# A change to a kernel

A Trainium2 kernel in raw Bass. Each change is traced through the code before it is run; then its result is given, and at the end why.

## The inputs

From the reference program:

~~~python
kernel_name = 'mk_recurrent_d1_jaxref_r8_2b962f'
~~~

The reference program's inputs, by name, type and shape:

~~~text
L0_attn_x: float32 [16, 256, 128]
L0_attn_wq: float32 [32, 4, 4]
L0_attn_wk: float32 [32, 4, 4]
L0_attn_wv: float32 [32, 4, 4]
L0_attn_wi: float32 [4, 384]
L0_attn_bi: float32 [4]
L0_attn_wf: float32 [4, 384]
L0_attn_bf: float32 [4]
L0_attn_ln_w: float32 [128]
L0_ffn_router_w: float32 [128, 8]
L0_ffn_router_b: float32 [8]
L0_ffn_w1: float32 [8, 128, 1024]
L0_ffn_b1: float32 [8, 1024]
L0_ffn_w2: float32 [8, 512, 128]
L0_ffn_b2: float32 [8, 128]
~~~

## The kernel

This version passes the check below. Parts that the changes do not touch are left out, as marked.

~~~python
import itertools
from contextlib import ExitStack
import concourse.bass as bass
from concourse import mybir
F32 = mybir.dt.float32
F32R = mybir.dt.float32r
BF16 = mybir.dt.bfloat16
I32 = mybir.dt.int32
ALU = mybir.AluOpType
ACT = mybir.ActivationFunctionType
AX = mybir.AxisListType
P = 128
def mlstm_moe_block(nc, x, wq, wk, wv, wi, bi, wf, bf, ln_w, router_w, router_b, w1, b1, w2, b2, out):
    B, S, D = x.shape
    NTOK = B * S
    T = NTOK // P
    NH = bi.shape[0]
    DH = D // NH
    DA = DH + 1
    E = w1.shape[0]
    H2 = w1.shape[2]
    HID = H2 // 2
    HC = HID // P
    R = B * NH
    NBLK = T + E - 1
    NX = 4
    CH = 3
    DW = D + 1
    assert NBLK % CH == 0 and S == 2 * P and D == P and R == 64
    NCH = NBLK // CH
    XG = 8
    TG = T // XG
    NV = (T + 2) // 3
    DVE_VL = (3, 5, 7, 8, 10)
    GS = 8
    FORGET = 3
    PICK_BANK = (2, 3, 3, 4)
    PICK_COL = (0, 0, S, 0)
    NBS = B // 4
    RIGHTS = {0: ((1, 0), (1, 1)), 1: ((1, 2), (1, 3))}
    RIGHTS.update({b: ((2 + (b - 2) // 4, (b - 2) % 4),) for b in range(2, 4 * (NBS - 1) - 2)})
    NEG = -1.0e30
    GROUPS = [(0, 4), (4, 4), (8, 4), (12, 4)]
    NPC = 8
    TP = T // NPC
    NSTEPS = 25
    GAMMA_AT = (9, 18, 27, 34)
    SCAT_AT = [t * 14 // T for t in range(T)]
    GT = 8
    EPS_LN = 1e-5
    EPS_N = 1e-8
    NL = E + 2 * NH
    VL = D + NL
    BIG = 3.0e38
    xs_dram = nc.dram_tensor("xs_sorted", (NBLK * P, DW), F32).ap()
    y_dram = nc.dram_tensor("y_tokens", (NTOK, D), F32).ap()
    nrow_dram = nc.dram_tensor("negated_rows", (E, H2), F32).ap()
# ... lines 58 to 61 left out
    with ctx:
        def sb(name, shape, dt=F32):
            return ctx.enter_context(nc.sbuf_tensor(name, shape, dt))
        def sem(name):
            return ctx.enter_context(nc.semaphore(name))
# ... lines 67 to 74 left out
        xsT = sb("xsT", [P, 2, D])
        w2_sb = sb("w2_sb", [P, E * HC * D])
        xs_sb = sb("xs_sb", [P, NX, CH, DW])
        ident = sb("ident", [P, P])
# ... lines 79 to 81 left out
        zeros = sb("zeros", [P, S])
# ... lines 83 to 96 left out
        NR = 64
# ... lines 98 to 106 left out
        rmax = sb("rmax", [P, T])
        oh = sb("oh", [P, E, T], BF16)
        ohc = sb("ohc", [P, E * T + 1], BF16)
        rank = sb("rank", [P, E * T + E + 1])
        pos3 = sb("pos3", [P, E, T])
        ecount_i = sb("ecount_i", [P, E], I32)
        epad_i = sb("epad_i", [P, E], I32)
        epad = sb("epad", [P, E])
        eend = sb("eend", [P, E])
        edelta = sb("edelta", [P, E])
        posf = sb("posf", [P, T])
        pos = sb("pos", [P, T], I32)
# ... lines 119 to 126 left out
        left = sb("left", [P, 4, S], BF16)
        sel = sb("sel", [P, NBS, S], BF16)
        lmask = sb("lmask", [P, 2, 4])
# ... lines 130 to 137 left out
        q_all = x_sb[:, :, :].rearrange("p t d -> p (t d)")
# ... lines 139 to 162 left out
        head_bank = ctx.enter_context(nc.psum_tensor("head_bank", [P, NH, 512], F32))
        bank = [ctx.enter_context(nc.psum_tensor(f"bank{i}", [P, 512], F32)) for i in (0, 1, 6, 7)]
        bank[2:2] = [head_bank[:, h, :] for h in range(NH)]
        xT_bank = [bank[i] for i in (0, 1, 6, 7)]
        NQA = 6
        s_x = [sem(f"s_x{i}") for i in range(XG)]
        s_small = sem("s_small")
        s_const = sem("s_const")
# ... lines 171 to 198 left out
        s_dm = sem("s_dm")
        s_sc = sem("s_sc")
        s_cm = sem("s_cm")
        s_o = sem("s_o")
        s_oe = sem("s_oe")
        s_xs = [sem(f"s_xs{i}") for i in range(NX)]
        s_xsp = sem("s_xsp")
        s_xse = sem("s_xse")
# ... lines 207 to 247 left out
        s_pick = sem("s_pick")
        s_picked = sem("s_picked")
        s_seld = sem("s_seld")
        s_qed = sem("s_qed")
        s_lf1 = sem("s_lf1")
        s_sel = sem("s_sel")
        s_rank = sem("s_rank")
# ... lines 255 to 259 left out
        s_pz = sem("s_pz")
        s_q = sem("s_q")
        s_qe = sem("s_qe")
# ... lines 263 to 271 left out
        s_xone = sem("s_xone")
        s_xr = sem("s_xr")
        s_gamma = sem("s_gamma")
        NSMALL = 7
# ... lines 276 to 348 left out
            def normalised(g):
                pool.wait_ge(s_rsq, g + 1)
                for t in (GS * g + 3, GS * g + 6, GS * g + 7):
                    pool.tensor_scalar(xn[:, t, :], x_sb[:, t, :], rstd[:, t:t + 1], nmr[:, t:t + 1],
                                       ALU.mult, ALU.add).then_inc(s_xnp, 1)
# ... lines 354 to 417 left out
        def _(act):
# ... lines 419 to 424 left out
            def rsqrt_start(g):
                gt = slice(GS * g, GS * (g + 1))
                act.wait_ge(s_var, g + 1)
                act.activation(ra[:, gt], veps[:, gt], ACT.Sqrt).then_inc(s_y0, 1)
            def normalised(g):
                act.wait_ge(s_rsq, g + 1)
                for t in (GS * g + 1, GS * g + 2, GS * g + 5):
                    act.activation(xn[:, t, :], x_sb[:, t, :], ACT.Identity, scale=rstd[:, t:t + 1],
                                   bias=nmr[:, t:t + 1]).then_inc(s_xna, 1)
            def xT_copy(q):
                act.wait_ge(s_xT, q + 1)
                act.activation(xnT[:, q * 512:(q + 1) * 512], xT_bank[q % 4][:, :], ACT.Copy).then_inc(s_xTe, 1)
            def evac_vl(c):
                n = min(3, T - 3 * c)
                act.wait_ge(s_vl, c + 1)
                src = bank[2 + c % 4][:, 0:n * VL].rearrange("p (t c) -> p t c", c=VL)
                act.activation(lgt[:, 3 * c:3 * c + n, :], src[:, :, D:VL], ACT.Copy)
                act.activation(u_all[:, 3 * c:3 * c + n, :, 1:DH],
                               src[:, :, 0:D].rearrange("p t (h d) -> p t h d", h=NH)[:, :, :, 0:DH - 1], ACT.Copy).then_inc(s_vla, 1)
# ... lines 444 to 476 left out
            def evac_q(c):
                act.wait_ge(s_q, c + 1)
                act.activation(q_all[:, c * 512:(c + 1) * 512], xT_bank[c % 4][:, :], ACT.Copy).then_inc(s_qe, 1)
            act.wait_ge(s_f, 1)
            act.activation(f_abs, f_tok, ACT.Abs).then_inc(s_e, 1)
# ... lines 482 to 487 left out
            act.wait_ge(s_gg2, 1)
            act.activation(gs[:, 0, :], bank[5][0:R, 0:S], ACT.Copy).then_inc(s_gs, 1)
            act.wait_ge(s_grest, 1)
            act.activation(gs[:, 1, :], grest, ACT.Copy).then_inc(s_gs, 1)
            evac_q(4)
            evac_q(5)
            def pick_copy(j, n):
                act.wait_ge(s_picked, j + 1)
                act.activation(sel[:, j:j + n, :].rearrange("p j s -> p (j s)"), bank[2 + j][:, 0:n * S], ACT.Copy).then_inc(s_sel, 1)
            def right_rows(j, h):
                act.activation(right[:, h, j, :], sel[:, j, :], ACT.Identity, scale=rmask[:, 0, h:h + 1],
                               bias=rmask[:, 1, h:h + 1]).then_inc(s_rt, 1)
# ... lines 500 to 502 left out
            right_rows(0, 2)
            right_rows(0, 3)
            pick_copy(1, 2)
            act.wait_ge(s_sel, 2)
            def forget_row():
                act.wait_ge(s_fd, 1)
                act.activation(fdiff, fdiff, ACT.Exp).then_inc(s_flr, 1)
            def decay(b, m):
                act.wait_ge(s_ld, 3 * b + m + 1)
                if b >= 2:
                    act.wait_ge(s_cm, 2 * (b - 1))
                act.activation(dm[:, b % 2, :, m, :], bank[(3 * b + m) % 2][:, :].rearrange("p (h t) -> p h t", h=NH),
                               ACT.Exp).then_inc(s_dm, 1)
            def evac_u(b):
                act.wait_ge(s_ut, b + 1)
                if b >= 1:
                    act.wait_ge(s_o, b)
                act.activation(uTs[:, :], bank[6][:, 0:S], ACT.Copy).then_inc(s_ute, 1)
            def outputs(b):
                act.wait_ge(s_o, b + 1)
                if b == FORGET:
                    act.activation(tm[:, :, :], bank[7][:, 3 * P:3 * P + 2 * R].rearrange("p (k r) -> p k r", k=2), ACT.Copy).then_inc(s_tm, 1)
                act.activation(u_all[:, 2 * b:2 * b + 2, :, 0:DH],
                               bank[7][:, 0:2 * D].rearrange("p (k h d) -> p k h d", k=2, h=NH), ACT.Copy).then_inc(s_oe, 1)
            def copy_w(j):
                e = act.value_load(bexp_i[0:1, j:j + 1], min_val=0, max_val=E - 1)
                if j >= 3:
                    act.wait_ge(s_h, j - 2)
                act.activation(wc[:, j % 3, HID:H2], w1_sb[:, bass.ds(e, 1), HID:H2], ACT.Copy).then_inc(s_wc, 1)
            def evac_xs(j):
                act.wait_ge(s_xsp, j + 1)
                if j >= 2:
                    act.wait_ge(s_h, j - 1)
                act.activation(xsT[0:P - 1, j % 2, :], bank[4 if j else 0][0:P - 1, 0:P], ACT.Copy).then_inc(s_xse, 1)
            def gate(j):
                act.wait_ge(s_hg, j + 1)
                if j >= 2:
                    act.wait_ge(s_uu, j - 1)
                act.activation(sg[:, j % 2, :, :].rearrange("p c t -> p (c t)"), bank[2 * (j % 2) + 1][:, :],
                               ACT.Sigmoid).then_inc(s_th, 1)
            for b in range(2):
                for m in range(3):
                    decay(b, m)
            for b in range(B):
                if b == B - 1:
                    act.wait_ge(s_cm, 2 * (B - 1))
                    gate(0)
                if b + 2 < B:
                    decay(b + 2, 0)
                evac_u(b)
                if b + 2 < B:
                    decay(b + 2, 1)
                    decay(b + 2, 2)
                outputs(b)
                if b == 0:
                    act.wait_ge(s_seld, 1)
                for j, h in RIGHTS.get(b, ()):
                    right_rows(j, h)
                if b == 1:
                    forget_row()
                if b == B - 2:
                    act.wait_ge(s_xone, 1)
                    evac_xs(0)
                    act.preload_act_table_set("sigmoid_and_others")
                if b == B - 4:
                    act.wait_ge(s_sub, 16 * E)
                    act.wait_ge(s_b1, 16)
                    act.wait_ge(s_bexp, 1)
                    copy_w(0)
                if b == B - 3:
                    copy_w(1)
            for j in range(NBLK + 2):
                if j + 1 < NBLK:
                    evac_xs(j + 1)
                if 1 <= j < NBLK - 1:
                    copy_w(j + 1)
                if 1 <= j < NBLK:
                    gate(j)
                if j >= 2:
                    act.wait_ge(s_yb, j - 1)
                    if j >= 4:
                        act.wait_ge(s_ye, j - 3)
                    act.activation(sy[:, j % 2, :], yb[:, j % 2, :], ACT.Sigmoid).then_inc(s_sy, 1)
            for g in range(NPC):
                act.wait_ge(s_sum, g + 1)
                act.activation(yg[:, g * TP:(g + 1) * TP, :], bank[g][:, :].rearrange("p (t d) -> p t d", d=D), ACT.Copy).then_inc(s_fina, 1)
        @block.vector
        def _(dve):
            chain = [0]
            def link(ins, fill=None):
                chain[0] += 1
                ins.then_inc(s_chain, 1)
                if fill:
                    nxt = next(fill, None)
                    if nxt is not None:
                        chain[0] += 1
                        nxt.then_inc(s_chain, 1)
                dve.wait_ge(s_chain, chain[0])
            def rsqrt_steps(v, n):
                a, b, y, y2 = ra[:, 0:n], rb_[:, 0:n], ry[:, 0:n], ry2[:, 0:n]
                yield dve.tensor_scalar(a.bitcast(I32), v.bitcast(I32), 1, None, ALU.logical_shift_right)
                yield dve.tensor_scalar(y.bitcast(I32), a.bitcast(I32), -1.0, float(0x5F3759DF), ALU.mult, ALU.add)
                for _ in range(3):
                    yield dve.tensor_tensor(a, y, y, ALU.mult)
                    yield dve.scalar_tensor_tensor(b, a, -0.5, v, ALU.mult, ALU.mult)
                    yield dve.scalar_tensor_tensor(y2, b, 1.5, y, ALU.add, ALU.mult)
                    y, y2 = y2, y
                return y
            def stats_of(g, t0, t1):
                for t in range(GS * g + t0, GS * g + t1):
                    if t % TG == 0:
                        dve.wait_ge(s_x[t // TG], 16)
                    last = dve.bn_stats(stats[:, t, :], x_sb[:, t, :])
                return last
            def variance(g):
                gt = slice(GS * g, GS * (g + 1))
                for t in range(GS * g, GS * (g + 1)):
                    last = dve.bn_aggr(mv[:, t, :], stats[:, t, :])
                link(last)
                dve.tensor_scalar(veps[:, gt], mv[:, gt, 1], EPS_LN, None, ALU.add).then_inc(s_var, 1)
            def newton(g):
                gt = slice(GS * g, GS * (g + 1))
                dve.wait_ge(s_var, g + 1)
                dve.wait_ge(s_y0, g + 1)
                link(dve.reciprocal(ry[:, gt], ra[:, gt]))
                link(dve.tensor_tensor(rb_[:, gt], ry[:, gt], ry[:, gt], ALU.mult))
                link(dve.scalar_tensor_tensor(ry2[:, gt], rb_[:, gt], -0.5, veps[:, gt], ALU.mult, ALU.mult))
                link(dve.scalar_tensor_tensor(rstd[:, gt], ry2[:, gt], 1.5, ry[:, gt], ALU.add, ALU.mult))
                dve.scalar_tensor_tensor(nmr[:, gt], mv[:, gt, 0], -1.0, rstd[:, gt], ALU.mult, ALU.mult).then_inc(s_rsq, 1)
                dve.wait_ge(s_rsq, g + 1)
            def normalised(g):
                for t in (GS * g, GS * g + 4):
                    dve.tensor_scalar(xn[:, t, :], x_sb[:, t, :], rstd[:, t:t + 1], nmr[:, t:t + 1],
                                      ALU.mult, ALU.add).then_inc(s_xn, 1)
            def evac_vl(c):
                n = min(3, T - 3 * c)
                dve.wait_ge(s_vl, c + 1)
                src = bank[2 + c % 4][:, 0:n * VL].rearrange("p (t c) -> p t c", c=VL)
                dve.tensor_copy(lgt[:, 3 * c:3 * c + n, :], src[:, :, D:VL])
                dve.tensor_copy(u_all[:, 3 * c:3 * c + n, :, 1:DH],
                                src[:, :, 0:D].rearrange("p t (h d) -> p t h d", h=NH)[:, :, :, 0:DH - 1]).then_inc(s_vld, 1)
            dve.memset(b2_sb[:, :, :], 0.0).then_inc(s_pz, 1)
            dve.memset(dflat[:, 1536:2304], 0.0).then_inc(s_pz, 1)
            dve.memset(ohc[:, 0:1], 0.0).then_inc(s_pz, 1)
            for g in range(T // GS):
                if g >= 1:
                    link(stats_of(g, GS // 2, GS))
                else:
# ... lines 651 to 661 left out
            for x in range(2):
                dve.tensor_reduce(rmask[:, 1 - x, :], cells[:, :, 3 * x:3 * x + 3, :].rearrange("p i g h -> p h i g"), AX.XY, ALU.add).then_inc(s_ind, 1)
                dve.tensor_reduce(lmask[:, x, :], cells[:, :, 3 * x:3 * x + 3, :], AX.XY, ALU.add).then_inc(s_ind, 1)
            evac_vl(7)
            evac_vl(8)
# ... lines 667 to 677 left out
            def route():
                yield dve.tensor_tensor(lg[:, :, :], lgt[:, :, 0:E], rb_sb[:, 0:E].unsqueeze(1).to_broadcast([P, T, E]), ALU.add)
                yield dve.tensor_reduce(rmax[:, :], lg[:, :, :], AX.X, ALU.max)
                yield dve.tensor_tensor(r1[:, :, :], lg[:, :, :], rmax[:, :].unsqueeze(2).to_broadcast([P, T, E]), ALU.is_equal)
                yield dve.tensor_tensor(lg[:, :, :], r1[:, :, :], desc8[:, :].unsqueeze(1).to_broadcast([P, T, E]), ALU.mult)
                yield dve.tensor_reduce(rmax[:, :], lg[:, :, :], AX.X, ALU.max)
# ... lines 684 to 701 left out
            dve.wait_ge(s_ns, 1)
            dve.scalar_tensor_tensor(nrest, mm, -1.0, ns[:, 0, :], ALU.mult, ALU.subtract).then_inc(s_nrest, 1)
            dve.wait_ge(s_gs, 1)
            dve.tensor_tensor(grest, bank[5][0:R, 0:S], gs[:, 0, :], ALU.subtract).then_inc(s_grest, 1)
            dve.wait_ge(s_nrest, 1)
            dve.tensor_copy(ns[:, 1, :], nrest).then_inc(s_ns, 1)
            dve.wait_ge(s_ns, 2)
            dve.tensor_tensor(ns[:, 2, :], nrest, ns[:, 1, :], ALU.subtract).then_inc(s_ns, 1)
            dve.wait_ge(s_gs, 2)
            dve.wait_ge(s_grest, 1)
            dve.tensor_tensor(gs[:, 2, :], grest, gs[:, 1, :], ALU.subtract).then_inc(s_gs, 1)
            dve.tensor_tensor(oh[:, :, :], rmax[:, :].unsqueeze(1).to_broadcast([P, E, T]),
                              desc8[:, :].unsqueeze(2).to_broadcast([P, E, T]), ALU.is_equal).then_inc(s_oh, 1)
            dve.wait_ge(s_oh, 1)
            dve.wait_ge(s_pz, 3)
            dve.tensor_tensor_scan(ohc[:, 1:E * T + 1], oh[:, :, :].rearrange("p e t -> p (e t)"),
                                   zeros[:, 0:E * T], 0.0, ALU.add, ALU.add).then_inc(s_ohc, 1)
            dve.wait_ge(s_ind, 4)
            dve.wait_ge(s_sel, 1)
            dve.tensor_scalar(left[:, 0, :], sel[:, 0, :], lmask[:, 0, 0:1], lmask[:, 1, 0:1], ALU.mult, ALU.add).then_inc(s_lfd, 1)
            for h in range(2):
                dve.tensor_scalar(right[:, h, 0, :], sel[:, 0, :], rmask[:, 0, h:h + 1], rmask[:, 1, h:h + 1],
                                  ALU.mult, ALU.add).then_inc(s_rtd, 1)
            dve.wait_ge(s_cs, 1)
            dve.wait_ge(s_mm, 1)
            dve.tensor_tensor(fdiff, bank[5][R:P, 0:S], mm, ALU.subtract).then_inc(s_fd, 1)
            dve.wait_ge(s_picked, 3)
            dve.tensor_copy(sel[:, 3, :], bank[4][:, 0:S]).then_inc(s_seld, 1)
            dve.tensor_scalar(left[:, 1, :], sel[:, 0, :], lmask[:, 0, 1:2], lmask[:, 1, 1:2], ALU.mult, ALU.add).then_inc(s_lf1, 1)
            def evac_q(c):
                dve.wait_ge(s_q, c + 1)
                dve.tensor_copy(q_all[:, c * 512:(c + 1) * 512], xT_bank[c % 4][:, :]).then_inc(s_qed, 1)
            dve.wait_ge(s_cnt, 1)
            dve.tensor_copy(rank[:, :], bank[7][:, 0:E * T + E + 1]).then_inc(s_rank, 1)
            evac_q(NQA)
            upto = rank[:, E * T:E * T + E + 1]
            dve.wait_ge(s_rank, 1)
            link(dve.scalar_tensor_tensor(ecount_i[:, :], upto[:, 1:E + 1], float(P - 1), upto[:, 0:E], ALU.add, ALU.subtract))
            link(dve.tensor_scalar(epad_i[:, :], ecount_i[:, :], 7, 7, ALU.logical_shift_right, ALU.logical_shift_left))
            link(dve.tensor_copy(epad[:, :], epad_i[:, :]))
            link(dve.tensor_tensor_scan(eend[:, :], epad[:, :], zeros[:, 0:E], 0.0, ALU.add, ALU.add))
            link(dve.tensor_tensor(edelta[:, :], eend[:, :], epad[:, :], ALU.subtract))
            link(dve.tensor_tensor(edelta[:, :], edelta[:, :], upto[:, 0:E], ALU.subtract))
            def positions():
                yield dve.tensor_tensor(pos3[:, :, :], rank[:, 0:E * T].rearrange("p (e t) -> p e t", e=E),
                                        edelta[:, :].unsqueeze(2).to_broadcast([P, E, T]), ALU.add)
                yield dve.tensor_tensor(pos3[:, :, :], pos3[:, :, :], oh[:, :, :], ALU.mult)
                yield dve.tensor_reduce(posf[:, :], pos3[:, :, :].rearrange("p e t -> p t e"), AX.X, ALU.add)
                dve.tensor_copy(pos[:, :], posf[:, :]).then_inc(s_pos, 1)
            def experts_of_blocks():
                yield dve.tensor_tensor(bcmp[:, :, :], blk_start[:, :].unsqueeze(2).to_broadcast([P, NBLK, E]),
                                        eend[:, :].unsqueeze(1).to_broadcast([P, NBLK, E]), ALU.is_ge)
                yield dve.tensor_reduce(bexp[:, :], bcmp[:, :, :], AX.X, ALU.add)
                yield dve.tensor_scalar(bexp[:, :], bexp[:, :], float(E - 1), None, ALU.min)
                dve.tensor_copy(bexp_i[:, :], bexp[:, :]).then_inc(s_bexp, 1)
                yield dve.tensor_tensor(vend[:, :], edelta[:, :], upto[:, 1:E + 1], ALU.add)
                yield dve.tensor_tensor(bcmp[:, :, :], blk_pos[:, :].unsqueeze(2).to_broadcast([P, NBLK, E]),
                                        vend[:, :].unsqueeze(1).to_broadcast([P, NBLK, E]), ALU.is_ge)
                yield dve.tensor_reduce(past[:, :], bcmp[:, :, :], AX.X, ALU.add)
                yield dve.tensor_tensor(past[:, :], past[:, :], bexp[:, :], ALU.subtract)
                yield dve.tensor_scalar(past_i[:, :], past[:, :], float(NTOK), None, ALU.mult)
            def copy_w(j):
                e = dve.value_load(bexp_i[0:1, j:j + 1], min_val=0, max_val=E - 1)
                if j >= 3:
                    dve.wait_ge(s_h, j - 2)
                dve.tensor_copy(wc[:, j % 3, 0:HID], w1_sb[:, bass.ds(e, 1), 0:HID]).then_inc(s_wv, 1)
            def weigh(b):
                dve.wait_ge(s_sc, b + 1)
                if b >= 2:
                    dve.wait_ge(s_ut, b - 1)
                for m0, m1 in ((0, 2), (2, 3)):
                    dve.wait_ge(s_dm, 3 * b + m1)
                    dve.tensor_tensor(cm[:, b % 2, :, m0:m1, :], dm[:, b % 2, :, m0:m1, :],
                                      head_bank[:, :, m0 * P:m1 * P].rearrange("p h (m t) -> p h m t", t=P), ALU.mult).then_inc(s_cm, 1)
            def left_rows(b):
                if b >= 4:
                    dve.wait_ge(s_ld, 3 * (b - 3))
                dve.tensor_scalar(left[:, b % 4, :], sel[:, b // 4, :], lmask[:, 0, b % 4:b % 4 + 1],
                                  lmask[:, 1, b % 4:b % 4 + 1], ALU.mult, ALU.add).then_inc(s_lf, 1)
            def last_columns(b):
                dve.wait_ge(s_oe, b + 2)
                rows = u_all[:, 2 * b:2 * b + 4, :, :]
                dve.tensor_reduce(rows[:, :, :, DH], rows[:, :, :, 1:DH], AX.X, ALU.add).then_inc(s_lc, 1)
            def attention():
                blocks = experts_of_blocks()
                for place in positions():
                    link(place)
                left_rows(2)
                for b in range(B):
                    weigh(b)
                    if b == 0:
                        evac_q(NQA + 1)
                    if b == 0:
                        dve.wait_ge(s_sel, 2)
                        dve.wait_ge(s_seld, 1)
                    if b + 3 < B:
                        left_rows(b + 3)
# ... lines 799 to 805 left out
                        dve.wait_ge(s_sub, 16 * E)
                        dve.wait_ge(s_b1, 16)
                        copy_w(0)
                    if b == B - 3:
                        copy_w(1)
                product(0)
                last_columns(B - 2)
            def normalise(g):
                b0, nb = GROUPS[g]
                nt = 2 * nb
                n = nt * NH
                uv = u_all[:, 2 * b0:2 * b0 + nt, :, 1:DA]
                rs = u_all[:, 2 * b0:2 * b0 + nt, :, 0]
                dve.wait_ge(s_lc, (b0 + nb) // 2)
                sq = sqs[g % 2]
                halves = [(i * nt // 2, (i + 1) * nt // 2) for i in range(2)]
                if g >= 2:
                    dve.wait_ge(s_gam, g - 1)
                for a, b in halves:
                    yield dve.tensor_tensor(sq[:, a:b, :, :], uv[:, a:b, :, :], uv[:, a:b, :, :], ALU.mult)
                for a, b in halves:
                    yield dve.tensor_reduce(ssum[:, a * NH:b * NH], sq[:, a:b, :, :], AX.X, ALU.add)
                dve.wait_ge(s_tm, 1)
                d4 = den[:, 0:n].rearrange("p (b k h) -> p b k h", k=2, h=NH)
                yield dve.scalar_tensor_tensor(den[:, 0:n].rearrange("p (t h) -> p t h", h=NH), rs, -1.0, rs, ALU.mult, ALU.max)
                yield dve.tensor_tensor(d4, d4, tm[:, :, :].rearrange("p k (h b) -> p b k h", h=NH)[:, b0:b0 + nb, :, :], ALU.max)
                yield dve.tensor_scalar(den[:, 0:n], den[:, 0:n], EPS_N, None, ALU.add)
                yield dve.reciprocal(rden[:, 0:n], den[:, 0:n])
                yield dve.scalar_tensor_tensor(ssum[:, 0:n], ssum[:, 0:n], 1.0 / DH, rden[:, 0:n], ALU.mult, ALU.mult)
                yield dve.tensor_tensor(ssum[:, 0:n], ssum[:, 0:n], rden[:, 0:n], ALU.mult)
                yield dve.tensor_scalar(veps[:, 0:n], ssum[:, 0:n], EPS_LN, None, ALU.add)
                y = yield from rsqrt_steps(veps[:, 0:n], n)
                yield dve.tensor_tensor(coef[:, 0:n], y, rden[:, 0:n], ALU.mult)
                for a, b in halves:
                    yield dve.tensor_tensor(sq[:, a:b, :, :], uv[:, a:b, :, :],
                                            coef[:, a * NH:b * NH].rearrange("p (t h) -> p t h", h=NH).unsqueeze(3).to_broadcast([P, b - a, NH, DH]),
                                            ALU.mult)
            def normalise_all(groups):
                for g in groups:
                    yield from normalise(g)
            def step(steps, count=1):
                for _ in range(count):
                    dve.wait_ge(s_norm, norms[0])
                    ins = next(steps, None)
                    if ins is None:
                        return False
                    norms[0] += 1
                    ins.then_inc(s_norm, 1)
                return True
            norms = [0]
            def finish():
                for g in range(NPC):
                    ts = slice(g * TP, (g + 1) * TP)
                    y = yg[:, ts, :]
                    hd = "p t (h d) -> p t h d"
                    dve.wait_ge(s_yg[g], 16)
                    dve.wait_ge(s_gam, len(GROUPS))
                    dve.tensor_tensor(y.rearrange(hd, h=NH), y.rearrange(hd, h=NH), u_all[:, ts, :, 1:DA],
                                      ALU.mult).then_inc(s_prod, 1)
            def product(j):
                dve.wait_ge(s_th, j + 1)
                dve.wait_ge(s_h, j + 1)
                if j >= 2:
                    dve.wait_ge(s_yp, j - 1)
                flat = "p c t -> p (c t)"
                dve.tensor_tensor(uT[:, j % 2, :, :].rearrange(flat), bank[2 * (j % 2)][:, :], sg[:, j % 2, :, :].rearrange(flat),
                                  ALU.mult).then_inc(s_uu, 1)
            def add_bias(j):
                e = dve.value_load(bexp_i[0:1, j:j + 1], min_val=0, max_val=E - 1)
                dve.wait_ge(s_yp, j + 1)
                if j >= 2:
                    dve.wait_ge(s_ye, j - 1)
                dve.tensor_tensor(yb[:, j % 2, :].unsqueeze(1), bank[6 + j % 2][:, 0:D].unsqueeze(1), b2_sb[:, bass.ds(e, 1), :], ALU.add).then_inc(s_yb, 1)
            def silu(j):
                dve.wait_ge(s_yb, j + 1)
                dve.wait_ge(s_sy, j + 1)
                c = j // CH - 2
                if c >= 0 and j % CH == 0:
                    dve.wait_ge(s_yst[c % NX], 16 * CH * (c // NX + 1))
                dve.tensor_tensor(ys_sb[:, (j // CH) % 2, j % CH, :], sy[:, j % 2, :], yb[:, j % 2, :], ALU.mult).then_inc(s_ye, 1)
            def token_index(c):
                dve.wait_ge(s_xs[c % NX], 16 * (c // NX + 1))
                dve.tensor_tensor(idx[:, CH * c:CH * (c + 1)], xs_sb[:, c % NX, :, D].bitcast(I32), past_i[:, CH * c:CH * (c + 1)],
                                  ALU.bitwise_or).then_inc(s_idx, 1)
            attention()
            dve.wait_ge(s_w2, 32)
            normals = normalise_all(range(len(GROUPS)))
            for j in range(NBLK + 2):
                if 1 <= j < NBLK - 1:
                    copy_w(j + 1)
                    step(normals)
                if 1 <= j < NBLK:
                    product(j)
                    step(normals)
                if j % CH == 1 and j < NBLK:
                    token_index(j // CH)
                if 1 <= j <= NBLK:
# ... lines 903 to 910 left out
        def _(pe):
            def keep_warm(n, b):
                for _ in range(n):
                    pe.matmul(bank[b][:, 0:S], zeros[:, 0:P], zeros[:, :], start=True, stop=True)
            def transposes(q):
                if q >= 4:
                    pe.wait_ge(s_xTe, q - 3)
                if q in (2, 4):
                    keep_warm(1, (0, 1, 6, 7)[q % 4])
                pe.wait_ge(s_xn, q + 1)
                pe.wait_ge(s_xna, 3 * (q // 2) + (3 if q % 2 else 2))
                pe.wait_ge(s_xnp, 3 * (q // 2) + (3 if q % 2 else 1))
                for i in range(4):
                    last = pe.transpose(xT_bank[q % 4][:, i * P:(i + 1) * P], xn[:, 4 * q + i, :], ident[:, :])
                last.then_inc(s_xT, 1)
            def vl_free(c):
                if c in DVE_VL:
                    pe.wait_ge(s_vld, DVE_VL.index(c) + 1)
                else:
                    pe.wait_ge(s_vla, c - len([i for i in DVE_VL if i < c]) + 1)
            def values(q):
                pe.wait_ge(s_xTe, q + 1)
                for t in range(4 * q, 4 * q + 4):
                    c = t // 3
                    if t % 3 == 0 and c >= 4:
                        vl_free(c - 4)
                    last = pe.matmul(bank[2 + c % 4][:, t % 3 * VL:(t % 3 + 1) * VL], xnT[:, t * P:(t + 1) * P], wvl[:, :],
                                     start=True, stop=True)
                    if t % 3 == 2 or t == T - 1:
                        last.then_inc(s_vl, 1)
# ... lines 941 to 960 left out
            def queries(c):
                if c >= 4:
                    pe.wait_ge(s_qe, c - 3)
                else:
                    pe.wait_ge(s_xTe, T // 4)
                pe.matmul(xT_bank[c % 4][:, :], wqk[:, :], xnT[:, c * 512:(c + 1) * 512], start=True, stop=True).then_inc(s_q, 1)
# ... lines 967 to 986 left out
            for j in range(NBS):
# ... lines 988 to 990 left out
                if j != 1:
                    last.then_inc(s_picked, 1)
            pe.wait_ge(s_oh, 1)
            pe.wait_ge(s_ohc, 1)
            pe.wait_ge(s_qe, 4)
            pe.matmul(bank[7][:, 0:E * T], tril[:, :], oh[:, :, :].rearrange("p e t -> p (e t)"), start=True, stop=False)
            pe.matmul(bank[7][:, 0:E * T], ones_bf[:, :], ohc[:, 0:E * T], start=False, stop=True)
            pe.matmul(bank[7][:, E * T:E * T + E + 1], ones_bf[:, :], ohc[:, 0:E * T + 1:T], start=True, stop=True).then_inc(s_cnt, 1)
            queries(6)
            def rowsT(j):
                if j % CH == 0:
                    pe.wait_ge(s_xs[j // CH % NX], 16 * (j // CH // NX + 1))
                if j >= 1:
                    pe.wait_ge(s_xse, j)
                pe.transpose(bank[4 if j else 0][:, 0:P], xs_sb[:, j // CH % NX, j % CH, 0:D], ident[:, :]).then_inc(s_xsp, 1)
            def log_decay(b, m):
                n = 3 * b + m
                j = b // 4
                s0 = P if m == 2 else 0
                t0 = P if m >= 1 else 0
                if n >= 2:
                    pe.wait_ge(s_dm, n - 1)
                if m == 0:
                    if b == 0:
                        pe.wait_ge(s_lfd, 1)
                        pe.wait_ge(s_rtd, 2)
                    elif b == 1:
                        pe.wait_ge(s_lf1, 1)
                    else:
                        pe.wait_ge(s_lf, b - 1)
                    pe.wait_ge(s_rt, NH * (j + 1) - 2)
                if m != 1:
                    pe.matmul(bank[n % 2][:, :], ident_bf[:, :], maskn[:, :, :].rearrange("p h t -> p (h t)"), start=True, stop=False)
                pe.matmul(bank[n % 2][:, :], left[:, b % 4, s0:s0 + P], right[:, :, j, t0:t0 + P],
                          start=(m == 1), stop=True).then_inc(s_ld, 1)
            def scores(b):
                if b // 2 < NQA:
                    pe.wait_ge(s_qe, b // 2 + 1)
                else:
                    pe.wait_ge(s_qed, b // 2 - NQA + 1)
                if b >= 1:
                    pe.wait_ge(s_cm, 2 * b)
                for k in range(2):
                    for h in range(NH):
                        hs = slice(h * DH, (h + 1) * DH)
                        last = pe.matmul(head_bank[:, h, 2 * k * P:(2 + k) * P], xnT[hs, b * S + k * P:b * S + (k + 1) * P],
                                         q_all[hs, b * S + k * P:(b + 1) * S], start=True, stop=True)
                last.then_inc(s_sc, 1)
            def values_sum(b):
                if b >= 1:
                    pe.wait_ge(s_ute, b)
                else:
                    pe.wait_ge(s_qed, 1)
                for k in range(2):
                    pe.wait_ge(s_cm, 2 * b + k + 1)
                    for h in range(NH):
                        last = pe.matmul(bank[6][h * DH:(h + 1) * DH, k * P:S], u_all[:, 2 * b + k, h, 0:DH],
                                         cm[:, b % 2, h, 2 * k:2 + k, :].rearrange("p m t -> p (m t)"),
                                         start=(k == 0), stop=(k == 1))
                last.then_inc(s_ut, 1)
            def token_rows(b):
                pe.wait_ge(s_ute, b + 1)
                if b >= 1:
                    pe.wait_ge(s_oe, b)
                else:
                    pe.wait_ge(s_qed, 2)
                if b == FORGET:
                    pe.wait_ge(s_flr, 1)
                    for k in range(2):
                        pe.transpose(bank[7][:, 3 * P + k * R:3 * P + (k + 1) * R], fdiff[:, k * P:(k + 1) * P], ident[R:P, R:P])
                for k in range(2):
                    last = pe.transpose(bank[7][:, k * P:(k + 1) * P], uTs[:, k * P:(k + 1) * P], ident[:, :])
                last.then_inc(s_o, 1)
            def hidden(j):
                pe.wait_ge(s_xse, j + 1)
                pe.wait_ge(s_wc, j + 1)
                if j >= 2:
                    pe.wait_ge(s_uu, j - 1)
                for k, done in ((1, s_hg), (0, s_h)):
                    if k == 0:
                        pe.wait_ge(s_wv, j + 1)
                    for c in range(HC):
                        m = (k * HC + c) * P
                        last = pe.matmul(bank[2 * (j % 2) + k][:, c * P:(c + 1) * P], wc[:, j % 3, m:m + P],
                                         xsT[:, j % 2, :], start=True, stop=True)
                    last.then_inc(done, 1)
            def down(j, e):
                pe.wait_ge(s_uu, j + 1)
                if j >= 2:
                    pe.wait_ge(s_yb, j - 1)
                for c in range(HC):
                    last = pe.matmul(bank[6 + j % 2][:, 0:D], uT[:, j % 2, c, :], w2_sb[:, bass.ds(e * (HC * D) + c * D, D)],
                                     start=(c == 0), stop=(c == HC - 1))
                last.then_inc(s_yp, 1)
            pe.wait_ge(s_maskc, 3)
            pe.wait_ge(s_uones, 1)
            pe.wait_ge(s_qe, 6)
            log_decay(0, 0)
            log_decay(0, 1)
            pe.wait_ge(s_sel, 2)
            pe.wait_ge(s_seld, 1)
            pe.wait_ge(s_grest, 1)
            pe.wait_ge(s_fd, 1)
            scores(0)
            log_decay(0, 2)
            pe.wait_ge(s_rank, 1)
            queries(7)
            for m in range(3):
                log_decay(1, m)
            for b in range(B):
                if b + 1 < B:
                    scores(b + 1)
                else:
                    pe.wait_ge(s_xone, 1)
                    hidden(0)
                if b + 2 < B:
                    log_decay(b + 2, 0)
                values_sum(b)
                if b + 2 < B:
                    log_decay(b + 2, 1)
                    log_decay(b + 2, 2)
                if b == B - 2:
                    pe.wait_ge(s_dm, 3 * B)
                    rowsT(0)
                if b == B - 1:
                    pe.wait_ge(s_cm, 2 * B)
                    rowsT(1)
                token_rows(b)
            pe.wait_ge(s_w2, 32)
            pe.wait_ge(s_bexp, 1)
            for j in range(1, NBLK + 1):
                if j + 1 < NBLK:
                    rowsT(j + 1)
                if j < NBLK:
                    hidden(j)
                if j == 1:
                    pe.wait_ge(s_ute, B)
                if j == 2:
                    pe.wait_ge(s_oe, B)
                if j >= 1:
                    down(j - 1, pe.value_load(bexp_i[0:1, j - 1:j], min_val=0, max_val=E - 1))
# ... lines 1132 to 1138 left out
            for g in range(NPC):
                pe.wait_ge(s_prod, g + 1)
                pe.matmul(bank[g][:, :], ident[:, :], yg[:, g * TP:(g + 1) * TP, :], start=False, stop=True).then_inc(s_sum, 1)
_INS = ["L0_attn_x", "L0_attn_wq", "L0_attn_wk", "L0_attn_wv", "L0_attn_wi", "L0_attn_bi", "L0_attn_wf", "L0_attn_bf",
        "L0_attn_ln_w", "L0_ffn_router_w", "L0_ffn_router_b", "L0_ffn_w1", "L0_ffn_b1", "L0_ffn_w2", "L0_ffn_b2"]
def kernel(**inputs):
# ... lines 1145 to 1150 left out
    for name in _INS:
        a = _np.ascontiguousarray(inputs[name])
        arrays[f"in_{name}"] = a
        args.append(nc.dram_tensor(f"in_{name}", a.shape, _mybir.dt.from_np(a.dtype), kind="ExternalInput").ap())
    shape = tuple(inputs["L0_attn_x"].shape)
    out = nc.dram_tensor("out_x", shape, _mybir.dt.float32, kind="ExternalOutput").ap()
# ... lines 1157 to 1160 left out
~~~

## The check

Each version is built for the chip and then run in the instruction-level simulator with its race detector on. The run must end, and the outputs must be finite and agree with the reference within bounds. A version can fail by a data race, a semaphore race, a deadlock, NaN or inf, wrong values, a read of memory that it has not written, or a refusal by the build. The simulator fills memory that was never written with NaN and refuses most reads of bytes that still belong to an earlier tile.

## Change 1, to the kernel above

~~~diff
--- before.py
+++ after.py
@@ -37,8 +37,8 @@
     PICK_BANK = (2, 3, 3, 4)
     PICK_COL = (0, 0, S, 0)
     NBS = B // 4
-    RIGHTS = {0: ((1, 0), (1, 1)), 1: ((1, 2), (1, 3))}
-    RIGHTS.update({b: ((2 + (b - 2) // 4, (b - 2) % 4),) for b in range(2, 4 * (NBS - 1) - 2)})
+    RIGHTS = {0: ((1, 2), (1, 3))}
+    RIGHTS.update({b: ((2 + (b - 1) // 4, (b - 1) % 4),) for b in range(1, 4 * (NBS - 2) + 1)})
     NEG = -1.0e30
     GROUPS = [(0, 4), (4, 4), (8, 4), (12, 4)]
     NPC = 8
@@ -107,12 +107,12 @@
         rmax = sb("rmax", [P, T])
         oh = sb("oh", [P, E, T], BF16)
         ohc = sb("ohc", [P, E * T + 1], BF16)
-        rank = sb("rank", [P, E * T + E + 1])
+        upto = sb("upto", [P, E + 1])
         pos3 = sb("pos3", [P, E, T])
         ecount_i = sb("ecount_i", [P, E], I32)
         epad_i = sb("epad_i", [P, E], I32)
         epad = sb("epad", [P, E])
-        eend = sb("eend", [P, E])
+        eend = sb("eend", [P, E + 1])
         edelta = sb("edelta", [P, E])
         posf = sb("posf", [P, T])
         pos = sb("pos", [P, T], I32)
@@ -164,7 +164,8 @@
         bank = [ctx.enter_context(nc.psum_tensor(f"bank{i}", [P, 512], F32)) for i in (0, 1, 6, 7)]
         bank[2:2] = [head_bank[:, h, :] for h in range(NH)]
         xT_bank = [bank[i] for i in (0, 1, 6, 7)]
-        NQA = 6
+        def rows_bank(j):
+            return bank[4][:, 0:P] if j >= 2 else bank[7][:, (2 + j) * P:(3 + j) * P]
         s_x = [sem(f"s_x{i}") for i in range(XG)]
         s_small = sem("s_small")
         s_const = sem("s_const")
@@ -248,7 +249,6 @@
         s_pick = sem("s_pick")
         s_picked = sem("s_picked")
         s_seld = sem("s_seld")
-        s_qed = sem("s_qed")
         s_lf1 = sem("s_lf1")
         s_sel = sem("s_sel")
         s_rank = sem("s_rank")
@@ -503,6 +503,8 @@
             right_rows(0, 2)
             right_rows(0, 3)
             pick_copy(1, 2)
+            act.wait_ge(s_picked, 3)
+            act.activation(sel[:, 3, :], bank[4][:, 0:S], ACT.Copy).then_inc(s_seld, 1)
             act.wait_ge(s_sel, 2)
             def forget_row():
                 act.wait_ge(s_fd, 1)
@@ -533,51 +535,63 @@
                 act.wait_ge(s_xsp, j + 1)
                 if j >= 2:
                     act.wait_ge(s_h, j - 1)
-                act.activation(xsT[0:P - 1, j % 2, :], bank[4 if j else 0][0:P - 1, 0:P], ACT.Copy).then_inc(s_xse, 1)
+                act.activation(xsT[0:P - 1, j % 2, :], rows_bank(j)[0:P - 1, :], ACT.Copy).then_inc(s_xse, 1)
             def gate(j):
                 act.wait_ge(s_hg, j + 1)
                 if j >= 2:
                     act.wait_ge(s_uu, j - 1)
                 act.activation(sg[:, j % 2, :, :].rearrange("p c t -> p (c t)"), bank[2 * (j % 2) + 1][:, :],
                                ACT.Sigmoid).then_inc(s_th, 1)
-            for b in range(2):
-                for m in range(3):
-                    decay(b, m)
+            decay(0, 0)
+            decay(0, 1)
+            evac_q(6)
+            decay(0, 2)
+            right_rows(1, 0)
+            decay(1, 0)
+            evac_q(7)
+            decay(1, 1)
+            decay(1, 2)
+            right_rows(1, 1)
             for b in range(B):
                 if b == B - 1:
                     act.wait_ge(s_cm, 2 * (B - 1))
                     gate(0)
                 if b + 2 < B:
                     decay(b + 2, 0)
+                if b == B - 2:
+                    act.wait_ge(s_xone, 1)
+                    evac_xs(0)
+                    evac_xs(1)
                 evac_u(b)
                 if b + 2 < B:
                     decay(b + 2, 1)
                     decay(b + 2, 2)
-                outputs(b)
-                if b == 0:
+                if b + 1 < B:
+                    outputs(b)
+                if b == 5:
                     act.wait_ge(s_seld, 1)
                 for j, h in RIGHTS.get(b, ()):
                     right_rows(j, h)
                 if b == 1:
                     forget_row()
                 if b == B - 2:
-                    act.wait_ge(s_xone, 1)
-                    evac_xs(0)
                     act.preload_act_table_set("sigmoid_and_others")
-                if b == B - 4:
+                if b == B - 6:
                     act.wait_ge(s_sub, 16 * E)
                     act.wait_ge(s_b1, 16)
                     act.wait_ge(s_bexp, 1)
                     copy_w(0)
-                if b == B - 3:
-                    copy_w(1)
-            for j in range(NBLK + 2):
+                if B - 6 < b < B - 3:
+                    copy_w(b - B + 6)
+            for j in range(1, NBLK + 2):
                 if j + 1 < NBLK:
                     evac_xs(j + 1)
-                if 1 <= j < NBLK - 1:
+                if 2 <= j < NBLK - 1:
                     copy_w(j + 1)
                 if 1 <= j < NBLK:
                     gate(j)
+                if j == 1:
+                    outputs(B - 1)
                 if j >= 2:
                     act.wait_ge(s_yb, j - 1)
                     if j >= 4:
@@ -644,6 +658,7 @@
             dve.memset(b2_sb[:, :, :], 0.0).then_inc(s_pz, 1)
             dve.memset(dflat[:, 1536:2304], 0.0).then_inc(s_pz, 1)
             dve.memset(ohc[:, 0:1], 0.0).then_inc(s_pz, 1)
+            dve.memset(eend[:, 0:1], 0.0).then_inc(s_pz, 1)
             for g in range(T // GS):
                 if g >= 1:
                     link(stats_of(g, GS // 2, GS))
@@ -725,32 +740,25 @@
             dve.wait_ge(s_cs, 1)
             dve.wait_ge(s_mm, 1)
             dve.tensor_tensor(fdiff, bank[5][R:P, 0:S], mm, ALU.subtract).then_inc(s_fd, 1)
-            dve.wait_ge(s_picked, 3)
-            dve.tensor_copy(sel[:, 3, :], bank[4][:, 0:S]).then_inc(s_seld, 1)
-            dve.tensor_scalar(left[:, 1, :], sel[:, 0, :], lmask[:, 0, 1:2], lmask[:, 1, 1:2], ALU.mult, ALU.add).then_inc(s_lf1, 1)
-            def evac_q(c):
-                dve.wait_ge(s_q, c + 1)
-                dve.tensor_copy(q_all[:, c * 512:(c + 1) * 512], xT_bank[c % 4][:, :]).then_inc(s_qed, 1)
+            rank = bank[7][:, 0:E * T]
             dve.wait_ge(s_cnt, 1)
-            dve.tensor_copy(rank[:, :], bank[7][:, 0:E * T + E + 1]).then_inc(s_rank, 1)
-            evac_q(NQA)
-            upto = rank[:, E * T:E * T + E + 1]
-            dve.wait_ge(s_rank, 1)
+            dve.wait_ge(s_pz, 4)
+            link(dve.tensor_copy(upto[:, :], bank[7][:, E * T:E * T + E + 1]))
             link(dve.scalar_tensor_tensor(ecount_i[:, :], upto[:, 1:E + 1], float(P - 1), upto[:, 0:E], ALU.add, ALU.subtract))
             link(dve.tensor_scalar(epad_i[:, :], ecount_i[:, :], 7, 7, ALU.logical_shift_right, ALU.logical_shift_left))
             link(dve.tensor_copy(epad[:, :], epad_i[:, :]))
-            link(dve.tensor_tensor_scan(eend[:, :], epad[:, :], zeros[:, 0:E], 0.0, ALU.add, ALU.add))
-            link(dve.tensor_tensor(edelta[:, :], eend[:, :], epad[:, :], ALU.subtract))
-            link(dve.tensor_tensor(edelta[:, :], edelta[:, :], upto[:, 0:E], ALU.subtract))
+            link(dve.tensor_tensor_scan(eend[:, 1:E + 1], epad[:, :], zeros[:, 0:E], 0.0, ALU.add, ALU.add))
+            link(dve.tensor_tensor(edelta[:, :], eend[:, 0:E], upto[:, 0:E], ALU.subtract))
             def positions():
-                yield dve.tensor_tensor(pos3[:, :, :], rank[:, 0:E * T].rearrange("p (e t) -> p e t", e=E),
-                                        edelta[:, :].unsqueeze(2).to_broadcast([P, E, T]), ALU.add)
+                dve.tensor_tensor(pos3[:, :, :], rank.rearrange("p (e t) -> p e t", e=E),
+                                  edelta[:, :].unsqueeze(2).to_broadcast([P, E, T]), ALU.add).then_inc(s_rank, 1)
+                dve.wait_ge(s_rank, 1)
                 yield dve.tensor_tensor(pos3[:, :, :], pos3[:, :, :], oh[:, :, :], ALU.mult)
                 yield dve.tensor_reduce(posf[:, :], pos3[:, :, :].rearrange("p e t -> p t e"), AX.X, ALU.add)
                 dve.tensor_copy(pos[:, :], posf[:, :]).then_inc(s_pos, 1)
             def experts_of_blocks():
                 yield dve.tensor_tensor(bcmp[:, :, :], blk_start[:, :].unsqueeze(2).to_broadcast([P, NBLK, E]),
-                                        eend[:, :].unsqueeze(1).to_broadcast([P, NBLK, E]), ALU.is_ge)
+                                        eend[:, 1:E + 1].unsqueeze(1).to_broadcast([P, NBLK, E]), ALU.is_ge)
                 yield dve.tensor_reduce(bexp[:, :], bcmp[:, :, :], AX.X, ALU.add)
                 yield dve.tensor_scalar(bexp[:, :], bexp[:, :], float(E - 1), None, ALU.min)
                 dve.tensor_copy(bexp_i[:, :], bexp[:, :]).then_inc(s_bexp, 1)
@@ -786,11 +794,10 @@
                 blocks = experts_of_blocks()
                 for place in positions():
                     link(place)
+                dve.tensor_scalar(left[:, 1, :], sel[:, 0, :], lmask[:, 0, 1:2], lmask[:, 1, 1:2], ALU.mult, ALU.add).then_inc(s_lf1, 1)
                 left_rows(2)
                 for b in range(B):
                     weigh(b)
-                    if b == 0:
-                        evac_q(NQA + 1)
                     if b == 0:
                         dve.wait_ge(s_sel, 2)
                         dve.wait_ge(s_seld, 1)
@@ -806,10 +813,9 @@
                         dve.wait_ge(s_sub, 16 * E)
                         dve.wait_ge(s_b1, 16)
                         copy_w(0)
-                    if b == B - 3:
-                        copy_w(1)
+                    if B - 4 < b < B - 1:
+                        copy_w(b - B + 4)
                 product(0)
-                last_columns(B - 2)
             def normalise(g):
                 b0, nb = GROUPS[g]
                 nt = 2 * nb
@@ -892,10 +898,13 @@
             normals = normalise_all(range(len(GROUPS)))
             for j in range(NBLK + 2):
                 if 1 <= j < NBLK - 1:
-                    copy_w(j + 1)
+                    if j >= 2:
+                        copy_w(j + 1)
                     step(normals)
                 if 1 <= j < NBLK:
                     product(j)
+                    if j == 1:
+                        last_columns(B - 2)
                     step(normals)
                 if j % CH == 1 and j < NBLK:
                     token_index(j // CH)
@@ -1000,9 +1009,9 @@
             def rowsT(j):
                 if j % CH == 0:
                     pe.wait_ge(s_xs[j // CH % NX], 16 * (j // CH // NX + 1))
-                if j >= 1:
+                if j >= 3:
                     pe.wait_ge(s_xse, j)
-                pe.transpose(bank[4 if j else 0][:, 0:P], xs_sb[:, j // CH % NX, j % CH, 0:D], ident[:, :]).then_inc(s_xsp, 1)
+                pe.transpose(rows_bank(j), xs_sb[:, j // CH % NX, j % CH, 0:D], ident[:, :]).then_inc(s_xsp, 1)
             def log_decay(b, m):
                 n = 3 * b + m
                 j = b // 4
@@ -1024,10 +1033,7 @@
                 pe.matmul(bank[n % 2][:, :], left[:, b % 4, s0:s0 + P], right[:, :, j, t0:t0 + P],
                           start=(m == 1), stop=True).then_inc(s_ld, 1)
             def scores(b):
-                if b // 2 < NQA:
-                    pe.wait_ge(s_qe, b // 2 + 1)
-                else:
-                    pe.wait_ge(s_qed, b // 2 - NQA + 1)
+                pe.wait_ge(s_qe, b // 2 + 1)
                 if b >= 1:
                     pe.wait_ge(s_cm, 2 * b)
                 for k in range(2):
@@ -1040,7 +1046,7 @@
                 if b >= 1:
                     pe.wait_ge(s_ute, b)
                 else:
-                    pe.wait_ge(s_qed, 1)
+                    pe.wait_ge(s_qe, 7)
                 for k in range(2):
                     pe.wait_ge(s_cm, 2 * b + k + 1)
                     for h in range(NH):
@@ -1053,7 +1059,7 @@
                 if b >= 1:
                     pe.wait_ge(s_oe, b)
                 else:
-                    pe.wait_ge(s_qed, 2)
+                    pe.wait_ge(s_qe, 8)
                 if b == FORGET:
                     pe.wait_ge(s_flr, 1)
                     for k in range(2):
@@ -1102,28 +1108,31 @@
                     scores(b + 1)
                 else:
                     pe.wait_ge(s_xone, 1)
+                    pe.wait_ge(s_dm, 3 * B)
                     hidden(0)
                 if b + 2 < B:
                     log_decay(b + 2, 0)
+                if b == B - 2:
+                    pe.wait_ge(s_oe, B - 2)
+                    rowsT(0)
+                    rowsT(1)
                 values_sum(b)
                 if b + 2 < B:
                     log_decay(b + 2, 1)
                     log_decay(b + 2, 2)
-                if b == B - 2:
-                    pe.wait_ge(s_dm, 3 * B)
-                    rowsT(0)
-                if b == B - 1:
-                    pe.wait_ge(s_cm, 2 * B)
-                    rowsT(1)
-                token_rows(b)
+                if b + 1 < B:
+                    token_rows(b)
             pe.wait_ge(s_w2, 32)
             pe.wait_ge(s_bexp, 1)
             for j in range(1, NBLK + 1):
+                if j == 1:
+                    pe.wait_ge(s_cm, 2 * B)
                 if j + 1 < NBLK:
                     rowsT(j + 1)
                 if j < NBLK:
                     hidden(j)
                 if j == 1:
+                    token_rows(B - 1)
                     pe.wait_ge(s_ute, B)
                 if j == 2:
                     pe.wait_ge(s_oe, B)
~~~

### Trace

1. The hunks in order.
   - `RIGHTS` is rescheduled.
   - SBUF `rank` becomes `upto` [P, E+1], and `eend` grows by one column.
   - `NQA` and `s_qed` go. `rows_bank(j)` puts block rows 0 and 1 in `bank[7]` columns 256:384 and 384:512, later rows in `bank[4]`.
   - ACT takes over the copy of `sel[:, 3, :]` (`s_seld`) and `evac_q(6)`, `evac_q(7)` (`s_qe`).
   - ACT moves `evac_xs(0)`, `evac_xs(1)`, `copy_w` and `outputs(B-1)`.
   - DVE adds a memset on `s_pz`, reads the ranks from PSUM, and moves `left[:, 1]`, `copy_w` and `last_columns`.
   - PE: `rowsT` waits on `s_xse` only for j >= 3; `rowsT(0)`, `rowsT(1)` and `token_rows(B-1)` move; the `s_qed` waits become `s_qe`.

2. Sizes: R = 64 with NH = 4 gives B = 16, so S = 256, T = 32 and NBS = 4. E*T is taken as 256 (E = 8, as `desc8` suggests).

3. `RIGHTS`: does every right row precede its reader? ACT writes (0,2), (0,3), then (1,0), (1,1) before the loop, (1,2), (1,3) at b = 0, j = 2 at b = 1..4, and j = 3 at b = 5..8. `pe.wait_ge(s_rt, NH * (j + 1) - 2)` asks 2, 6, 10, 14. `log_decay(4,0)`, `(8,0)` and `(12,0)` issue at PE b = 2, 6, 10; the counts 6, 10, 14 arrive at ACT b = 0, 4, 8. The needed rows exist, and no cycle forms.

4. `sel[:, 3, :]`: three picks increment `s_picked` (j = 0, 2, 3). ACT waits for 3, reads `bank[4]` and raises `s_seld`. PE waits on `s_seld` before `scores(0)` overwrites bank 4, and DVE waits on it before `left_rows` reaches j = 3. ACT waits on it at b = 5, its first j = 3 use. Lines 988 to 990 of the picks are left out.

5. Query evacuation: `queries(6)` issues before `log_decay(0,0)`, so ACT's `evac_q(6)` after `decay(0,1)` can run. `queries(7)` follows `pe.wait_ge(s_rank, 1)`. ACT meets `decay(1,0)` before `evac_q(7)`; `log_decay(1,0)` asks `s_dm` 2 and `s_lf1`, both available. `log_decay(1,1)` asks 3 and `log_decay(1,2)` asks 4, which `decay(1,0)` supplies. `s_qe` reaches 7 and 8; `values_sum(0)` waits for 7 before writing bank 6, and `token_rows(0)` for 8 before bank 7.

6. Routing on DVE: the fourth memset makes `s_pz` 4, and `wait_ge(s_pz, 4)` precedes the read of `eend[:, 0:1]`. The older wait for 3 still covers the ohc memset, since these increments come from one FIFO engine. `upto` is written and linked before use. `eend[:, 0:E]` is the exclusive start, equal to the old `eend - epad`; block comparison uses 1:E+1. `pos3` has one PSUM input (`rank`) and one SBUF input, which is legal. `s_rank` rises on that read, after the linked `upto` copy, so `queries(7)` overwrites bank 7 only when both reads are finished.

7. `copy_w`: ACT does 0 at b = 10, then 1 and 2 at b = 11, 12, then `copy_w(3)` at j = 2 behind `s_h` >= 1. DVE does 1 and 2 at b = 13, 14. Three slots, each filled once before reuse. The placement of `s_bexp` in DVE's loop is partly left out.

8. Tail order: at j = 1 PE runs `rowsT(2)` after `s_cm` 32, so bank 4 is free, then `hidden(1)`, `token_rows(15)`, and `down(0)` after `s_ute` 16. ACT runs `evac_xs(2)`, `gate(1)`, `outputs(15)`. DVE runs `product(1)`, then `last_columns(14)` waiting for `s_oe` 16. `product(1)` needs only `gate(1)` and `hidden(1)`, which precede. `down(1)` into bank 7 waits for `s_oe` 16. No cycle is visible.

9. Bank 7 at b = 14. PE waits `s_oe` >= 14, so `outputs(13)` has finished reading bank 7. It then issues `rowsT(0)` and `rowsT(1)`:
   `pe.transpose(rows_bank(j), ...).then_inc(s_xsp, 1)`.
   `rowsT(0)` writes columns 256:384 and raises `s_xsp` to 1. ACT, past `s_xone`, does `evac_xs(0)`: `act.wait_ge(s_xsp, j + 1)` with j = 0 passes at 1, and it reads `bank[7][0:127, 256:384]`.

10. What holds `rowsT(1)` until that read ends? The old line `if j >= 1: pe.wait_ge(s_xse, j)` did; it is now `if j >= 3`. The `s_xs` wait applies only at j % 3 == 0. Nothing remains between the two transposes, so `rowsT(1)` writes `bank[7][:, 384:512]` unordered with ACT's read of the same bank in all four quadrants.

11. Do disjoint columns excuse it? Columns 256:384 and 384:512 share no bytes. The Trainium skill's PSUM page says that a TensorE write and a ScalarE access to one bank and quadrant collide even at disjoint columns, that the hardware does not arbitrate, and that guarding must go by bank. `bank[7]` is 512 fp32, exactly one 2 KiB bank. Could ACT be late on every schedule? After `outputs(13)` it has no right rows and no `copy_w` at b = 13, so it may already stand at the `s_xsp` wait; no semaphore puts its read after `rowsT(1)`.

12. Other bank 7 uses nearby: `token_rows(14)` waits `s_ute` 15, raised by `evac_u(14)`, which ACT issues after both `evac_xs` copies on its strict FIFO queue. That pair closes. `rowsT(2)` lies in bank 4, and `rowsT(3)` waits `s_xse` 3. Only the 0/1 pair is open.

13. Weighing: values, counts, slots and waits elsewhere hold on the printed lines. The one open place is `rowsT(1)` against `evac_xs(0)` in bank 7, a PSUM bank conflict with no ordering semaphore. A check that looked only at bytes would let it through; a check by bank would report it. The forecast is a data race there.

Verdict before the run: it fails with a data race (chance of passing: 36 in 100).

### Result

The version failed with a data race.

~~~text
PsumBankConflict: PSUM bank conflict (core 0): Activation READ(bank7) and the earlier PE WRITE(bank7) both use PSUM bank 7, partitions 0-31, and nothing orders them: the earlier instruction is PE instruction #470 and engine Activation is only synchronized with PE instructions through #469.
Prior Instruction I-5049 :  PE Matmult out=[dt.float32@bank7_set+384:[[512, 128], [1, 128]]] in=[dt.float32@ident_set:[[128, 128], [1, 128]], dt.float32@xs_sb_set+129:[[1548, 128], [1, 128]]] start_tensor_calc=True stop_tensor_calc=True is_transpose=True tile_size=(128, 128) tile_position=(0, 0)  update:S[s_xsp]++1
Current Instruction I-942 : ACT Activation wait:S[s_xsp]>=1 out=[dt.float32@xsT_set:[[256, 127], [1, 128]]] in=[dt.float32@bank7_set+256:[[512, 127], [1, 128]], 0, 1, 0] func=ActivationFunctionType.Copy  update:S[s_xse]++1
~~~

## Trying a fix

Step 10 found this fault: PE #470 is `rowsT(1)` writing bank 7 from column 384, while ACT I-942 is `evac_xs(0)` reading from column 256 behind `s_xsp>=1`, the count of #469, `rowsT(0)`. Holding that read until `s_xsp` is 2 covers both writes.

~~~diff
--- before.py
+++ after.py
@@ -533,5 +533,5 @@
                 act.activation(wc[:, j % 3, HID:H2], w1_sb[:, bass.ds(e, 1), HID:H2], ACT.Copy).then_inc(s_wc, 1)
             def evac_xs(j):
-                act.wait_ge(s_xsp, j + 1)
+                act.wait_ge(s_xsp, max(j + 1, 2))
                 if j >= 2:
                     act.wait_ge(s_h, j - 1)
~~~

Both transposes precede count 2, so neither ACT read can meet `rowsT(1)`. PE issues them back to back with no wait on `s_xse` between, so no cycle forms; later blocks keep their old count. `token_rows(14)` still follows both copies through `s_ute` 15. The remaining risk is a second fault in the moved tail, hidden so far and partly resting on left-out lines; steps 7 and 8 make it small. Chance of passing: 87 in 100.

The patched version passed the check.

The pass confirms that waiting for `s_xsp` 2 removes the reported conflict and that the other hunks hold together in the simulator; none of them was tested alone, and the patched version was not run on a chip. The patch cures the fault. It gives up the overlap of block 0's copy with block 1's transpose. Restoring PE's `s_xse` wait for j = 1 would be another place to mend.

## Why change 1 failed

The deciding rule, in the message and on the Trainium skill's PSUM page, is that two engines must be ordered per bank and quadrant, disjoint columns included. Before the change block rows 0 and 1 used banks 0 and 4, and `rowsT(1)` also waited for `s_xse` 1. By that page an overlap on a chip would raise `PSUM_COLLISION` and give wrong data, so a chip is at risk too (not run).

The trace in hindsight. Steps 9 to 11 decided it and hold: the `s_xsp` value of 1, the dropped `s_xse` wait, and the bank rule at disjoint columns. Step 2 took E*T as 256 from E = 8, and steps 4 and 7 touched left-out lines; the finding needs none of these. The patched version, which differs only in the count that the first evacuation waits for, passed the simulator's check, so the moved query copies, the `eend` shift, the `copy_w` slots and the tail order of steps 3 to 8 hold there.

To carry over. When a change puts two TensorE outputs in one PSUM bank and quadrant and drops the wait between them, check that the first reader's semaphore value covers the later write there, or that the later write still waits for that read by another path, since disjoint columns do not separate engines.
